# A change to a kernel

A Trainium2 kernel in Tile for eight cores. Each change is traced through the code before it is run; then its result is given, and at the end why.

## The inputs

From the reference program:

~~~python
kernel_name = 'mk_seq_postln_d1_jaxref_r8_c85992'
~~~

The reference program's inputs, by name, type and shape, before any split over the cores:

~~~text
L0_attn_h: bfloat16 [4, 1024, 128]
L0_attn_ln_w: bfloat16 [2, 128]
L0_attn_ln_b: bfloat16 [2, 128]
L0_attn_Wk: bfloat16 [2, 128, 128]
L0_attn_Wv: bfloat16 [2, 128, 128]
L0_attn_Wr: bfloat16 [2, 128, 128]
L0_attn_Wo: bfloat16 [2, 128, 128]
L0_ffn_router_w: bfloat16 [128, 8]
L0_ffn_router_b: bfloat16 [8]
L0_ffn_w_c_fc: bfloat16 [8, 128, 512]
L0_ffn_b_c_fc: bfloat16 [8, 1, 512]
L0_ffn_w_gate: bfloat16 [8, 128, 512]
L0_ffn_b_gate: bfloat16 [8, 1, 512]
L0_ffn_w_c_proj: bfloat16 [8, 512, 128]
L0_ffn_b_c_proj: bfloat16 [8, 1, 128]
~~~

## The kernel

This version passes the check below. Parts that the changes do not touch are left out, as marked.

~~~python
import numpy as np
import concourse.bass as bass
import concourse.tile as tile
from concourse import mybir
from concourse.replica_groups import get_cc_xor_peer_info
F32 = mybir.dt.float32
F16 = mybir.dt.float16
BF16 = mybir.dt.bfloat16
ALU = mybir.AluOpType
ACTF = mybir.ActivationFunctionType
AX = mybir.AxisListType
ENG = mybir.EngineType
NE = 4
CAP = 307
CP = 308
SP_ = 384
D = 128
CH = 256
NCH = 2
NT = 8
def input_shard_spec():
    batch = ("core_a", "core_b")
    return {
        "L0_attn_h": (batch, "hbm", None),
        "L0_ffn_w_c_fc": ("hbm", None, None),
        "L0_ffn_b_c_fc": ("hbm", None, None),
        "L0_ffn_w_gate": ("hbm", None, None),
        "L0_ffn_b_gate": ("hbm", None, None),
        "L0_ffn_w_c_proj": ("hbm", None, None),
        "L0_ffn_b_c_proj": ("hbm", None, None),
    }
class Env:
    pass
def kernel(tc, ins, outs):
# ... lines 35 to 37 left out
    with (
        tc.sbuf_pool(name="const", bufs=1) as cp,
        tc.sbuf_pool(name="work", bufs=3) as wp,
        tc.tile_pool(name="dram", bufs=1, space=bass.MemoryType.DRAM) as dp,
    ):
        g.cp, g.wp, g.dp = cp, wp, dp
# ... lines 44 to 47 left out
            with tc.psum_pool(name="ps2", bufs=1, reuse_waits="tile") as pp:
                _moe(tc, nc, cc, g, pp)
def _load(tc, nc, ins, g):
    cp = g.cp
    nc.scalar.preload_act_table_set("silu_and_others")
    hb = g.hb = cp.tile([128, NCH, 2, D], BF16, name="hb")
    hsrc = ins["L0_attn_h"][0].rearrange("(c p j) d -> p c j d", c=NCH, p=128)
    nc.sync.dma_start(out=hb[:], in_=hsrc)
    w_raw = g.w_raw = cp.tile([128, 4, 2, D], BF16, name="w_raw")
    def wload(eng, k, nm):
        eng.dma_start(out=w_raw[:, k], in_=ins[nm].rearrange("l e d -> e l d"))
    vec = g.vec = cp.tile([4, D], BF16, name="vec")
    fvec = g.fvec = cp.tile([32, D], BF16, name="fvec")
    wload(nc.scalar, 1, "L0_attn_Wv")
    wload(nc.sync, 0, "L0_attn_Wk")
    nc.sync.dma_start(out=vec[0:2], in_=ins["L0_attn_ln_w"][:, :])
    wload(nc.scalar, 2, "L0_attn_Wr")
    nc.sync.dma_start(out=vec[2:4], in_=ins["L0_attn_ln_b"][:, :])
    wload(nc.sync, 3, "L0_attn_Wo")
    nc.sync.dma_start(out=fvec[0:16], in_=ins["L0_ffn_b_c_fc"].rearrange("e o (t p) -> (e o t) p", p=128))
    nc.sync.dma_start(out=fvec[16:32], in_=ins["L0_ffn_b_gate"].rearrange("e o (t p) -> (e o t) p", p=128))
    rw = cp.tile([128, 8], BF16, name="rw")
    rb = g.rb = cp.tile([128, 8], BF16, name="rb")
    nc.sync.dma_start(out=rw[:], in_=ins["L0_ffn_router_w"][:, :])
    nc.sync.dma_start(out=rb[:], in_=ins["L0_ffn_router_b"][:].partition_broadcast(128))
    pid_s = nc.sync.partition_id()
    h4 = (pid_s % 2) * 4
    rwl = g.rwl = cp.tile([128, 2, NE], BF16, name="rwl")
    rbl = g.rbl = cp.tile([128, 2, NE], BF16, name="rbl")
    wfc = g.wfc = cp.tile([128, NE, 512], BF16, name="wfc")
    wga = g.wga = cp.tile([128, NE, 512], BF16, name="wga")
    wpr = g.wpr = cp.tile([128, NE, 4, D], BF16, name="wpr")
    nc.sync.dma_start(out=wga[:], in_=ins["L0_ffn_w_gate"].rearrange("e c h -> c e h"))
    nc.sync.dma_start(out=wfc[:], in_=ins["L0_ffn_w_c_fc"].rearrange("e c h -> c e h"))
    nc.sync.dma_start(out=wpr[:], in_=ins["L0_ffn_w_c_proj"].rearrange("e (t p) c -> p e t c", p=128))
    for k, o4 in enumerate((h4, 4 - h4)):
        nc.sync.dma_start(out=rwl[:, k], in_=ins["L0_ffn_router_w"][:, bass.ds(o4, 4)])
        nc.sync.dma_start(out=rbl[:, k], in_=ins["L0_ffn_router_b"][bass.ds(o4, 4)].partition_broadcast(128))
    bpr = g.bpr = cp.tile([128, NE, D], BF16, name="bpr")
    pin = g.pin = tc.keep_in_program_order
    g.carry = [cp.tile([128, 1], F32, name="carry%d" % l) for l in range(2)]
    for l in range(2):
        nc.gpsimd.memset(g.carry[l][:], 0.0)
    identf = g.identf = cp.tile([128, 128], F32, name="identf")
    nc.gpsimd.memset(identf[:], 0.0)
    nc.gpsimd.affine_select(out=identf[:], in_=identf[:], compare_op=ALU.not_equal, fill=1.0, base=0,
                            pattern=[[-1, 128]], channel_multiplier=1)
    identb = g.identb = cp.tile([128, 128], BF16, name="identb")
    nc.gpsimd.memset(identb[:], 0.0)
    nc.gpsimd.affine_select(out=identb[:], in_=identb[:], compare_op=ALU.not_equal, fill=1.0, base=0,
                            pattern=[[-1, 128]], channel_multiplier=1)
    zf = g.zf = cp.tile([128, 512], BF16, name="zf")
    g.zf_ins = pin(nc.vector.memset(zf[:], 0.0))
    mhalf = g.mhalf = cp.tile([128, 2], F32, name="mhalf")
    pin(nc.vector.memset(mhalf[:], -0.5))
    decay = g.decay = cp.tile([128, CH], F32, name="decay")
    pin(nc.vector.memset(decay[:], 0.95))
    zero = g.zero = cp.tile([128, CH], F32, name="zero")
    pin(nc.vector.memset(zero[:], 0.0))
    dk = g.dk = cp.tile([128, 2 * CH], F32, name="dk")
    for c in range(2):
        pin(nc.vector.tensor_tensor_scan(dk[:, c * CH:(c + 1) * CH], decay[:], zero[:],
                                         dk[:, c * CH - 1:c * CH] if c else 1.0, ALU.mult, ALU.add))
    identh = g.identh = cp.tile([128, 128], F16, name="identh")
    nc.gpsimd.tensor_copy(identh[:], identf[:])
    nc.gpsimd.memset(bpr[:], 0.0)
    ones = g.ones = cp.tile([128, 128], BF16, name="ones")
    lows = g.lows = cp.tile([128, 128], BF16, name="lows")
    sel4 = g.sel4 = cp.tile([128, NE, 128], BF16, name="sel4")
    rsel = g.rsel = cp.tile([128, 3, 128], BF16, name="rsel")
    nc.gpsimd.memset(ones[:], 1.0)
    nc.gpsimd.memset(lows[:], 0.0)
    g.lgp = cp.tile([128, NT, 8], F32, name="lgp")
    g.x1r = cp.tile([128, 4, D], BF16, name="x1r")
    g.recv1 = cp.tile([128, 2, 2 * D], BF16, name="recv1")
    g.recv2 = [cp.tile([128, 8, 2 * D], BF16, name="recv2_%d" % c) for c in range(2)]
    g.shared = [g.carry[0][:], g.carry[1][:], g.lgp[:], g.x1r[:], g.recv1[:], g.recv2[0][:], g.recv2[1][:]]
    nc.sync.dma_start(out=bpr[0:1], in_=ins["L0_ffn_b_c_proj"].rearrange("e o c -> o e c"))
    g.rw = rw
def _weights(tc, nc, g, psT, psW, pin, fill):
    cp, identb, w_raw = g.cp, g.identb, g.w_raw
    wT = g.wT = cp.tile([128, 3, 2, D], BF16, name="wT")
    woT = g.woT = cp.tile([128, 2, D], F32, name="woT")
    cols = g.cols = cp.tile([128, 4], F32, name="cols")
    colb = cp.tile([128, 2], BF16, name="colb")
    cb = g.cb = cp.tile([128, 6], F32, name="cb")
    pw = psW("pw", (128, 1024), BF16)
    for k in (1, 0, 2):
        for l in range(2):
            nc.tensor.transpose(pw[:, (k * 2 + l) * 128:(k * 2 + l + 1) * 128], w_raw[:, k, l], identb[:])
    pwv = pw[:, 0:768].rearrange("p (k l d) -> p k l d", k=3, l=2)
    pin(nc.vector.tensor_copy(wT[:, :, 0], pwv[:, :, 0]))
    g.w1_copy = lambda: nc.scalar.activation(wT[:, :, 1], pwv[:, :, 1], ACTF.Copy)
    pv = g.pv
    nc.tensor.transpose(pv[:, 0:4], g.vec[:], identb[0:4, 0:4])
    pin(nc.vector.tensor_copy(cols[:], pv[:, 0:4]))
    pin(nc.vector.tensor_copy(colb[:], pv[:, 2:4]))
    po = psW("pwo", (128, 1024), BF16)
    for l in range(2):
        nc.tensor.transpose(po[:, l * 128:(l + 1) * 128], w_raw[:, 3, l], identb[:])
    g.wo_copy = lambda: nc.scalar.activation(woT[:], po[:, 0:256].rearrange("p (l d) -> p l d", l=2), ACTF.Copy)
    pc = psT("pc")
    def bias_cols(l):
        for k in range(3):
            nc.tensor.matmul(pc[:, l * 3 + k:l * 3 + k + 1], lhsT=wT[:, k, l], rhs=colb[:, l:l + 1], start=True, stop=True)
        for k, f in enumerate((1.0, 0.025, 0.5)):
            pin(nc.vector.tensor_scalar(cb[:, k * 2 + l:k * 2 + l + 1], pc[:, l * 3 + k:l * 3 + k + 1], f, None, ALU.mult))
    g.bias_cols = bias_cols
def _late_consts(tc, nc, g):
    cp, lows, sel4, rsel = g.cp, g.lows, g.sel4, g.rsel
    P = nc.gpsimd
    P.memset(sel4[:], 0.0)
    P.memset(rsel[:], 0.0)
    P.affine_select(out=lows[:], in_=lows[:], compare_op=ALU.is_gt, fill=-1.0, base=0, pattern=[[1, 128]],
                    channel_multiplier=-1)
    iot = g.iot = cp.tile([128, CP], F16, name="iot")
    P.iota(iot[:], pattern=[[1, CP]], base=0, channel_multiplier=0, allow_small_or_imprecise_dtypes=True)
    for e in range(NE):
        row = 50 if e % 2 == 0 else 114
        P.affine_select(out=sel4[:, e, e:e + 1], in_=sel4[:, e, e:e + 1], compare_op=ALU.not_equal, fill=1.0, base=-row,
                        pattern=[[0, 1]], channel_multiplier=1)
    sidx = g.sidx = cp.tile([128, 5], F32, name="sidx")
    P.iota(sidx[:, 0:3], pattern=[[128, 3]], base=0, channel_multiplier=1, allow_small_or_imprecise_dtypes=True)
    P.iota(sidx[:, 3:5], pattern=[[128, 2]], base=64, channel_multiplier=1, allow_small_or_imprecise_dtypes=True)
    P.iota(sidx[64:128, 2:3], pattern=[[0, 1]], base=0, channel_multiplier=1, allow_small_or_imprecise_dtypes=True)
    rmask = g.rmask = cp.tile([128, NE, 8], BF16, name="rmask")
    P.memset(rmask[:], 1.0)
    P.memset(rmask[:, :, 0:1], 0.0)
    P.memset(rsel[0:1, 0], 1.0)
    P.memset(rsel[0:1, 1, 0:64], 1.0)
    P.memset(rsel[0:1, 2, 64:128], 1.0)
    g.a = []
    for e in range(NE):
        a = cp.tile([128, 4, SP_], BF16, name="a%d" % e)
        if e % 2:
            P.memset(a[:, :, 0:64], 0.0)
            P.memset(a[:, :, 64 + CAP:SP_], 0.0)
        else:
            P.memset(a[:, :, CAP:SP_], 0.0)
        g.a.append(a)
def _gate_consts(tc, nc, g):
    cp, P = g.cp, nc.gpsimd
    low = -1e30
    msk = cp.tile([128, 2, 2, 5, 8], F32, name="msk")
# ... lines 192 to 194 left out
        for pr in range(2):
# ... lines 196 to 199 left out
    gc = g.gc = cp.tile([128, 2, 2, 5, 8], F32, name="gc")
    rb = g.rbl[:].rearrange("p k e -> p (k e)").unsqueeze(1).to_broadcast([128, 20, 8])
    P.tensor_tensor(gc[:].rearrange("p v q t e -> p (v q t) e"), msk[:].rearrange("p v q t e -> p (v q t) e"), rb, ALU.add)
    gT16 = g.gT16 = cp.tile([128, 2, 512], F16, name="gT16")
    P.memset(gT16[:], 0.0)
def _ln_stats(tc, nc, wp, srcs, g, bufs=4, fills=(0, 0, 0)):
    n = len(srcs)
    st = wp.tile([128, n, 6], F32, name="st", bufs=bufs)
    mv = wp.tile([128, n, 2], F32, name="mv", bufs=bufs)
    ve = wp.tile([128, n], F32, name="ve", bufs=bufs)
    rs = wp.tile([128, n], F32, name="rs", bufs=bufs)
    nm = wp.tile([128, n], F32, name="nm", bufs=bufs)
    pin = tc.keep_in_program_order
    for i in range(n):
        k = pin(nc.vector.bn_stats(st[:, i], srcs[i]))
    if fills[0]:
        g.fill(k, fills[0])
    for i in range(n):
        pin(nc.vector.bn_aggr(mv[:, i], st[:, i]))
    k = pin(nc.vector.tensor_scalar(ve[:], mv[:, :, 1], 1e-5, None, ALU.add))
    if fills[1]:
        g.fill(k, fills[1])
    nc.gpsimd.tensor_tensor(rs[:], ve[:], g.mhalf[:], ALU.pow)
    def finish():
        k = finish.nm = pin(nc.vector.scalar_tensor_tensor(nm[:], mv[:, :, 0], -1.0, rs[:], ALU.mult, ALU.mult))
        if fills[2]:
            g.fill(k, fills[2])
        return rs, nm
    finish.rs, finish.ve = rs, k
    return finish
def _mix(tc, nc, cc, g, pp):
    cp, wp = g.cp, g.wp
    hb, identf, identb, decay, dk = g.hb, g.identf, g.identb, g.decay, g.dk
    def psT(name, shape=(128, 512), dt=F32):
        return pp.tile(list(shape), dt, name=name, tag="T", bufs=3)
    def psK(name, shape=(128, 512), dt=F32):
        return pp.tile(list(shape), dt, name=name, tag="K", bufs=2)
    def psW(name, shape=(128, 512), dt=F32):
        return pp.tile(list(shape), dt, name=name, tag="W", bufs=2)
    pin = g.pin
    F = pp.tile([128, 512], F32, name="F", tag="F", bufs=1)
    def fill(after, n):
        for _ in range(n):
            m = nc.tensor.matmul(F[:], lhsT=g.zf[:, 0:128], rhs=g.zf[:], start=True, stop=True)
            tc.add_manual_dep(m.ins, after.ins.name, mybir.DependencyInfo(mybir.DependencyClass.Sync,
                                                                         mybir.DependencyReason.DATA), reason="fill")
            pin(m)
    g.fill = fill
    fill(g.zf_ins, 10)
    x1f = g.x1f = cp.tile([128, 4, D], F32, name="x1f")
    x1b = g.x1b = cp.tile([128, 4, D], BF16, name="x1b")
    X1 = [None] * NCH
    V = nc.vector
    def stats(l, c):
        src = hb[:, c] if l == 0 else X1[c]
        return _ln_stats(tc, nc, wp, [src[:, j] for j in range(2)], g, fills=(2, 1, 0) if l else (0, 0, 0))
    def normed(l, c, fin):
        src = hb[:, c] if l == 0 else X1[c]
        rs, nm = fin()
        xn = wp.tile([128, 2, D], F32, name="xn")
        nc.scalar.activation(xn[:, 0], src[:, 0], ACTF.Identity, bias=nm[:, 0:1], scale=rs[:, 0:1])
        pin(V.tensor_scalar(xn[:, 1], src[:, 1], rs[:, 1:2], nm[:, 1:2], ALU.mult, ALU.add))
        pt = psT("pt")
        ptv = pt[:, 0:CH].rearrange("d (p j) -> d j p", j=2)
        for j in range(2):
            nc.tensor.transpose(ptv[:, j], xn[:, j], identf[:])
        return pt
    def kvr(l, c, pt):
        hi = wp.tile([128, CH], F16, name="hi")
        lo = wp.tile([128, CH], F16, name="lo")
# ... lines 270 to 272 left out
        dst = [pk[:, 0:CH], pk[:, CH:2 * CH], pt[:, CH:2 * CH]]
# ... lines 274 to 277 left out
        nc.tensor.matmul(dst[2], lhsT=wT[:, 2, l], rhs=hi[:], start=True, stop=False, skip_group_check=True)
        nc.tensor.matmul(dst[2], lhsT=wT[:, 2, l], rhs=lo[:], start=False, stop=True, skip_group_check=True)
        return dst
    def value(l, pv):
        vs = wp.tile([128, CH], F32, name="vs")
        pin(nc.scalar.activation(vs[:], pv, ACTF.Identity, bias=cb[:, 2 + l:3 + l], scale=0.025))
        return vs
    def gate(l, c, pr):
        tn = wp.tile([128, CH], F32, name="tn")
        pin(nc.scalar.activation(tn[:], pr, ACTF.Tanh, bias=cb[:, 4 + l:5 + l], scale=0.5))
        th = wp.tile([128, CH], F32, name="th")
        pin(nc.scalar.activation(th[:], tn[:], ACTF.Copy, bias=1.0))
        q = wp.tile([128, CH], F32, name="q", bufs=4)
        nc.gpsimd.tensor_tensor(q[:], th[:], dk[:, c * CH:(c + 1) * CH], ALU.mult)
        return th, q
    def prod(l, k, vs):
        kv = wp.tile([128, CH], F32, name="kv")
        g.last = pin(V.scalar_tensor_tensor(kv[:], k, cb[:, l:l + 1], vs[:], ALU.add, ALU.mult))
        return kv
    def scan(kv, S_prev):
        S = wp.tile([128, CH], F32, name="S", bufs=4)
        init = 0.0 if S_prev is None else S_prev[:, CH - 1:CH]
        g.last = pin(V.tensor_tensor_scan(S[:], decay[:, 0:CH], kv[:], init, ALU.mult, ALU.add))
        return S
    def gated(th, S):
        y0 = wp.tile([128, CH], F32, name="y0", bufs=4)
        g.last = pin(V.tensor_tensor(y0[:], th[:], S[:], ALU.mult))
        return y0
    def back(l, c, y0, q):
        y = wp.tile([128, CH], F32, name="y")
        pin(V.scalar_tensor_tensor(y[:], q[:], g.carry[l][:], y0[:], ALU.mult, ALU.add))
        yv = y[:].rearrange("e (p j) -> e j p", j=2)
        W = psW("W")
# ... lines 311 to 314 left out
        x = wp.tile([128, 2, D], F32, name="x", tag="x%d" % l, bufs=3)
# ... lines 316 to 318 left out
    def carry(l, S):
        for arm in tc.SwitchCoreId([ENG.Pool]):
            r = arm.logical % 8
            peer = get_cc_xor_peer_info(arm.logical, 1, node_id_4=arm.node_id_4)
            if r % 2 == 0:
                cc.remote_dma(g.carry[l][:], S[:, CH - 1:CH], remote_sem=cc.sems[l], pid=peer.peer_pid,
                              routing_id=peer.peer_routing_id, dma_engine_mask=peer.peer_dma_mask)
            else:
                cc.wait_inc(cc.sems[l], bin(peer.peer_dma_mask).count("1"), acquire=[g.carry[l][:]])
    g.pv = psT("pv", (128, 1024), BF16)
    fin = [stats(0, c) for c in range(NCH)]
    for l in range(2):
        pt = [normed(l, c, fin[c]) for c in range(NCH)]
# ... lines 332 to 356 left out
        W = [back(l, c, *yq[c]) for c in range(NCH)]
# ... lines 358 to 363 left out
    fcols = g.fcols = cp.tile([128, 32], F32, name="fcols")
# ... lines 365 to 369 left out
    rwc = cp.tile([128, 8], F32, name="rwc")
    sw = cp.tile([128, 8], F32, name="sw")
# ... lines 372 to 379 left out
    for c in range(NCH):
        x = W[c][0]
        pt = psT("pt1")
        for j in range(2):
            nc.tensor.transpose(pt[:, j * 128:(j + 1) * 128], x[:, j], identf[:])
        xT = wp.tile([128, 2, D], F32, name="xT")
# ... lines 386 to 400 left out
    def swap(sem, pairs, acquire):
        for arm in tc.SwitchCoreId([ENG.Pool]):
            peer = get_cc_xor_peer_info(arm.logical, 1, node_id_4=arm.node_id_4)
            dst, src = pairs(arm.logical % 2)
            cc.remote_dma(dst, src, remote_sem=sem, pid=peer.peer_pid, routing_id=peer.peer_routing_id,
                          dma_engine_mask=peer.peer_dma_mask)
            cc.wait_inc(sem, bin(peer.peer_dma_mask).count("1"), acquire=acquire)
    def own(h):
        v = g.lgp[:, 4 * h:4 * h + 4].rearrange("p i e -> p (i e)")
        return v, v
# ... lines 411 to 416 left out
def _moe(tc, nc, cc, g, pp):
    cp, wp, dp = g.cp, g.wp, g.dp
    lgp, identh, x1f, fcols = g.lgp, g.identh, g.x1f, g.fcols
    x1b = [g.x1r[:, i] for i in range(4)] + [g.x1b[:, i] for i in range(4)]
    def psA(name, shape=(128, 512), dt=F32):
        return pp.tile(list(shape), dt, name=name, tag="A", bufs=3)
    def psB(name, shape=(128, 512), dt=F32):
        return pp.tile(list(shape), dt, name=name, tag="B", bufs=3)
    O = [pp.tile([128, 4, D], F32, name="O%d" % h, tag="O%d" % h, bufs=1) for h in range(2)]
    def fill(after, n):
        for _ in range(n):
            m = nc.tensor.matmul(O[0][:], lhsT=g.zf[:, 0:128], rhs=g.zf[:], start=True, stop=False, skip_group_check=True)
            tc.add_manual_dep(m.ins, after.ins.name, mybir.DependencyInfo(mybir.DependencyClass.Sync,
                                                                         mybir.DependencyReason.DATA), reason="fill")
            pin(m)
    pin = g.pin
    V = nc.vector
    def small(shape, name, dt=F32):
        return cp.tile([128, *shape], dt, name=name)
# ... lines 436 to 445 left out
    for h in range(1, 2):
        pin(nc.tensor.matmul(O[h][:], lhsT=g.zf[:, 0:128], rhs=g.hb[:], start=True, stop=False, skip_group_check=True))
    nc.vector.tensor_tensor(oh1[:], lgp[:], bc(m1[:]), ALU.is_equal)
    nc.vector.scalar_tensor_tensor(lg2[:], oh1[:], -1e30, lgp[:], ALU.mult, ALU.add)
    nc.vector.tensor_tensor(oh[:, 0], lgp[:, :, bass.ds(hv4, NE)], bc4(m1[:]), ALU.is_equal)
    nc.vector.tensor_reduce(m2[:], lg2[:], AX.X, ALU.max)
    nc.vector.tensor_tensor(oh[:, 1], lg2[:, :, bass.ds(hv4, NE)], bc4(m2[:]), ALU.is_equal)
    psb = small([NE, 8], "psb", BF16)
    ohq = oh[:].rearrange("p k (c j) e -> p (k c) j e", j=2)
    nc.vector.tensor_tensor(psb[:].rearrange("p e q -> p q e"), ohq[:, :, 0], ohq[:, :, 1], ALU.add)
    pi = small([NE, 8], "pi", BF16)
    nc.vector.tensor_tensor_scan(pi[:].rearrange("p e q -> p (e q)"), g.rmask[:].rearrange("p e q -> p (e q)"),
                                 psb[:].rearrange("p e q -> p (e q)"), 0.0, ALU.mult, ALU.add)
    pb = psB("pbase")
    pin(nc.tensor.matmul(pb[:, 0:32], lhsT=g.lows[:], rhs=psb[:].rearrange("p e q -> p (e q)"), start=True, stop=False))
    nc.tensor.matmul(pb[:, 0:32], lhsT=g.ones[:], rhs=pi[:].rearrange("p e q -> p (e q)"), start=False, stop=True)
    cm = small([8, 2, NE], "cm")
    base = pb[:, 0:32].rearrange("p (e q) -> p q e", q=8)
    ohv = ohq
    k = nc.vector.scalar_tensor_tensor(cm[:, :, 0], base, 1.0, ohv[:, :, 0], ALU.add, ALU.mult)
    b2 = small([8, NE], "b2")
    nc.vector.scalar_tensor_tensor(b2[:], base, 1.0, ohv[:, :, 0], ALU.add, ALU.add)
    nc.vector.tensor_tensor(cm[:, :, 1], b2[:], ohv[:, :, 1], ALU.mult)
    fill(k, 4)
    posd = small([NT, NE], "posd")
    cmg = cm[:].rearrange("p (k c) j e -> p k (c j) e", k=2)
    for s in range(2):
        w = bass.ds(4 - hv4 if s == 0 else hv4, 4)
        nc.vector.scalar_tensor_tensor(posd[:, 4 * s:4 * s + 4], cmg[:, 0, w], -1.0, cmg[:, 1, w], ALU.add, ALU.add)
    pg = small([NE, NT], "pg", F16)
    nc.vector.tensor_copy(pg[:].rearrange("p e i -> p i e"), posd[:])
    drow = dp.tile([2, NE, 2, 512], F16, name="drow")
    def rows(q, src):
        pt = psB("prow", (32, 1024), F16)
        nc.tensor.transpose(pt[:, 0:128], src[:].rearrange("p e i -> p (e i)"), identh[:])
        sb = cp.tile([32, 128], F16, name="row%d" % q)
        pin(nc.scalar.activation(sb[:], pt[:, 0:128], ACTF.Copy))
        nc.sync.dma_start(out=drow[q].rearrange("e h (i p) -> (e h i) p", p=128), in_=sb[:])
    pos = cp.tile([128, NE, 2, 512], F16, name="pos")
    def positions():
        rows(0, pg)
        for pr in range(2):
            src = drow[0, 2 * pr:2 * pr + 2].rearrange("e h t -> e (h t)")
            nc.sync.dma_start(out=pos[:, 2 * pr:2 * pr + 2].rearrange("p e s t -> p e (s t)"), in_=src.partition_broadcast(128))
    gT = cp.tile([128, 2, 512], BF16, name="gT")
    dm = small([NT], "dm")
    pth = small([NT], "pth")
    p12 = small([2, NT], "p12")
    g12 = small([2, NT, NE], "g12")
    gbf = small([NT, NE], "gbf")
    gov = small([NE, NT], "gov", F16)
    def over_a():
        pin(V.tensor_tensor(dm[:], m1[:], m2[:], ALU.subtract))
        pin(nc.scalar.activation(pth[:], dm[:], ACTF.Tanh, scale=0.5))
    def over_b():
        pin(V.tensor_scalar(p12[:, 0], pth[:], 0.5, 0.5, ALU.mult, ALU.add))
        pin(V.tensor_scalar(p12[:, 1], pth[:], -0.5, 0.5, ALU.mult, ALU.add))
    def over_c():
        pin(V.tensor_tensor(g12[:].rearrange("p k i e -> p (k i) e"), oh[:].rearrange("p k i e -> p (k i) e"),
                            p12[:].rearrange("p k i -> p (k i)").unsqueeze(2).to_broadcast([128, 2 * NT, NE]), ALU.mult))
    def over_d():
        for s in range(2):
            w = bass.ds(4 - hv4 if s == 0 else hv4, 4)
            pin(V.tensor_tensor(gbf[:, 4 * s:4 * s + 4], g12[:, 0, w], g12[:, 1, w], ALU.add))
    def over_e():
        pin(V.scalar_tensor_tensor(gov[:].rearrange("p e i -> p i e"), posd[:], float(CAP) - 0.5, gbf[:], ALU.is_gt, ALU.mult))
        rows(1, gov)
        nc.sync.dma_start(out=g.gT16[0:4], in_=drow[1])
        nc.gpsimd.tensor_copy(gT[:], g.gT16[:])
    Sm = cp.tile([128, NE, NT, CP], BF16, name="Sm")
    xd = cp.tile([128, NE, SP_], BF16, name="xd")
    P = cp.tile([128, 2, 5, 2, 512], BF16, name="P")
    gs = cp.tile([128, 2, 5], F32, name="gs")
    for e in range(NE):
        if e % 2:
            nc.gpsimd.memset(xd[:, e, 0:64], 0.0)
            nc.gpsimd.memset(xd[:, e, 64 + CAP:SP_], 0.0)
        else:
            nc.gpsimd.memset(xd[:, e, CAP:SP_], 0.0)
    def onehot(e, i, eng=None):
        x = (eng or V).tensor_scalar(Sm[:, e, i], g.iot[:], posd[:, i, e:e + 1], None, ALU.is_equal)
        if eng is None:
            pin(x)
    acc = {}
    def dispatch(e, i):
        if i == 0:
            acc[e] = psB("acc")
        nc.tensor.matmul(acc[e][:, 0:CAP], lhsT=x1b[i], rhs=Sm[:, e, i, 0:CAP], start=(i == 0), stop=(i == NT - 1))
    def dispatched(e):
        off = 64 * (e % 2)
        pin(nc.scalar.activation(xd[:, e, off:off + CAP], acc[e][:, 0:CAP], ACTF.Copy))
    us = {}
    def hidden(n):
        e, t = divmod(n, 4)
        off = 64 * (e % 2)
        pga = psA("pga")
        ph = psA("ph")
        nc.tensor.matmul(pga[:, 0:CAP], lhsT=g.wga[:, e, t * 128:(t + 1) * 128], rhs=xd[:, e, off:off + CAP], start=True, stop=True)
        nc.tensor.matmul(ph[:, 0:CAP], lhsT=g.wfc[:, e, t * 128:(t + 1) * 128], rhs=xd[:, e, off:off + CAP], start=True, stop=True)
        gsb = wp.tile([128, CP], F32, name="gsb")
        pin(nc.scalar.activation(gsb[:, 0:CAP], pga[:, 0:CAP], ACTF.Identity, bias=fcols[:, 16 + n:17 + n]))
        u = us[n] = wp.tile([128, CP], F32, name="u")
        pin(V.scalar_tensor_tensor(u[:, 0:CAP], ph[:, 0:CAP], fcols[:, n:n + 1], gsb[:, 0:CAP], ALU.add, ALU.mult))
    def silu(n):
        e, t = divmod(n, 4)
        off = 64 * (e % 2)
        pin(nc.scalar.activation(g.a[e][:, t, off:off + CAP], us[n][:, 0:CAP], ACTF.Silu))
    sg = {}
    def gates_a(pr):
        pgs = psB("pgs")
        parts = (((0, 0),), ((0, 1),), ((0, 2), (1, 0)), ((1, 1),), ((1, 2),))
        for ti, part in enumerate(parts):
            for n, (eo, ch) in enumerate(part):
                nc.tensor.matmul(pgs[:, ti * 8:ti * 8 + 8], lhsT=xd[:, 2 * pr + eo, ch * 128:(ch + 1) * 128],
                                 rhs=g.rwl[:].rearrange("p k e -> p (k e)"), start=(n == 0), stop=(n == len(part) - 1))
        zb = wp.tile([128, 2, 5, 8], F32, name="zb")
        pin(V.tensor_tensor(zb[:].rearrange("p v t e -> p v (t e)"), pgs[:, 0:40].unsqueeze(1).to_broadcast([128, 2, 40]),
                            g.gc[:, :, pr].rearrange("p v t e -> p v (t e)"), ALU.add))
        sg[pr] = zb
    def gates_b(pr):
        mx = wp.tile([128, 2, 5], F32, name="mx")
        pin(V.tensor_reduce(mx[:], sg[pr][:], AX.X, ALU.max))
        sg[pr] = mx
    def gates_c(pr):
        df = wp.tile([128, 5], F32, name="df")
        pin(V.tensor_tensor(df[:], sg[pr][:, 0], sg[pr][:, 1], ALU.subtract))
        tg = wp.tile([128, 5], F32, name="tg")
        pin(nc.scalar.activation(tg[:], df[:], ACTF.Tanh, scale=0.5))
        sg[pr] = tg
    def gates_d(pr):
        pin(V.tensor_scalar(gs[:, pr], sg[pr][:], 0.5, 0.5, ALU.mult, ALU.add))
    prow = ((0, 0, 128, 0), (1, 0, 128, 0), (2, 0, 64, 0), (2, 64, 128, 1), (3, 0, 128, 1), (4, 0, 128, 1))
    def pbuild(pr, k, eng=None):
        ti, r0, r1, eo = prow[k]
        x = (eng or V).tensor_scalar(P[r0:r1, pr, ti], pos[r0:r1, 2 * pr + eo], g.sidx[r0:r1, ti:ti + 1],
                                     gs[r0:r1, pr, ti:ti + 1], ALU.is_equal, ALU.mult)
        if eng is None:
            pin(x)
    v = lambda p, i: p[:, i * 128:(i + 1) * 128]
    o = [cp.tile([128, 5, D], BF16, name="o%d" % pr) for pr in range(2)]
    po = {}
    def project(e, t):
        pr, odd = divmod(e, 2)
        if not odd and t == 0:
            po[pr] = (psB("po1"), psB("po2"))
        po1, po2 = po[pr]
        tiles = ((v(po2, 0), 2, False), (v(po2, 1), 0, False), (v(po2, 2), 0, False)) if odd else \
            ((v(po1, 0), 0, True), (v(po1, 1), 0, False), (v(po2, 0), 1, True))
        if t == 0:
            for dst, sel, fresh in tiles:
                pin(nc.tensor.matmul(dst, lhsT=g.rsel[:, sel], rhs=g.bpr[:, e], start=fresh, stop=False, skip_group_check=True))
        for n, (dst, sel, fresh) in enumerate(tiles):
            nc.tensor.matmul(dst, lhsT=g.a[e][:, t, n * 128:(n + 1) * 128], rhs=g.wpr[:, e, t], start=False,
                             stop=(t == 3), skip_group_check=True)
    def projected(e):
        pr, odd = divmod(e, 2)
        po1, po2 = po[pr]
        if odd:
            pin(nc.scalar.activation(o[pr][:, 2:5], po2[:, 0:384].rearrange("p (c d) -> p c d", c=3), ACTF.Copy))
        else:
            pin(nc.scalar.activation(o[pr][:, 0:2], po1[:, 0:256].rearrange("p (c d) -> p c d", c=2), ACTF.Copy))
    def combine(pr, tiles, halves=(0, 1)):
        for s in halves:
            for i in range(4):
                for ti in tiles:
                    nc.tensor.matmul(O[s][:, i], lhsT=P[:, pr, ti, s, i * 128:(i + 1) * 128], rhs=o[pr][:, ti], start=False,
                                     stop=False, skip_group_check=True)
    for i in range(NT):
        onehot(3, i, nc.gpsimd)
    for i in range(NT):
        onehot(0, i)
        dispatch(0, i)
        if i == 0:
            pin(V.tensor_copy(pg[:].rearrange("p e i -> p i e"), posd[:]))
            positions()
    for i in range(NT):
        onehot(1, i)
    dispatched(0)
    for n in range(16):
        hidden(n)
        if n:
            silu(n - 1)
        if n == 0:
            for i in range(NT):
                dispatch(1, i)
        if n < 4:
            for i in (2 * n, 2 * n + 1):
                onehot(2, i)
                dispatch(2, i)
        if n == 1:
            dispatched(1)
        if n == 3:
            gates_a(0)
            over_a()
        if n == 4:
            gates_b(0)
            over_b()
        if n == 5:
            gates_c(0)
            over_c()
        if n == 6:
            dispatched(2)
            gates_d(0)
            over_d()
            pbuild(0, 0)
            pbuild(0, 4, nc.gpsimd)
            pbuild(0, 5, nc.gpsimd)
        if 5 <= n < 9:
            dispatch(3, 2 * (n - 5))
            dispatch(3, 2 * (n - 5) + 1)
        if n in (7, 8, 9):
            pbuild(0, n - 6)
        if 5 <= n < 9:
            project(0, n - 5)
        if n == 9:
            dispatched(3)
            projected(0)
            over_e()
            project(1, 0)
            project(1, 1)
        if n == 10:
            gates_a(1)
            project(1, 2)
            project(1, 3)
            combine(0, (0, 1))
        if n == 11:
            projected(1)
            gates_b(1)
            gates_c(1)
        if n == 12:
            gates_d(1)
            pbuild(1, 4, nc.gpsimd)
            pbuild(1, 5, nc.gpsimd)
            pbuild(1, 0)
        if n == 13:
            pbuild(1, 1)
            combine(0, (2, 3, 4))
            for t in range(4):
                project(2, t)
        if n == 14:
            pbuild(1, 2)
        if n == 15:
            projected(2)
            pbuild(1, 3)
            combine(1, (0, 1))
            for t in range(3):
                project(3, t)
    silu(15)
    project(3, 3)
    projected(3)
    p8 = psB("p8")
    for e in range(NE):
        nc.tensor.matmul(p8[:, 0:D], lhsT=g.sel4[:, e], rhs=o[e // 2][:, 2 if e % 2 == 0 else 4], start=(e == 0),
                         stop=(e == NE - 1))
    r8 = cp.tile([128, D], BF16, name="r8")
    nc.scalar.activation(r8[:], p8[:, 0:D], ACTF.Copy)
    for s in range(2):
        combine(1, (2, 3, 4), (s,))
        for i in range(4):
            nc.tensor.matmul(O[s][:, i], lhsT=gT[:, s, i * 128:(i + 1) * 128], rhs=r8[:], start=False, stop=True,
                             skip_group_check=True)
    pb16 = cp.tile([128, 512], BF16, name="pb16")
    Of = [O[h][:].rearrange("p i d -> p (i d)") for h in range(2)]
    nc.scalar.activation(pb16[:], Of[0], ACTF.Copy)
    x1h = x1f[:].rearrange("p i d -> p (i d)")
    t1 = cp.tile([128, 2, 256], F32, name="t1")
    for c in range(2):
        nc.vector.tensor_tensor(t1[:, c], Of[1][:, c * 256:(c + 1) * 256], x1h[:, c * 256:(c + 1) * 256], ALU.add)
    s1 = cc.sems[4]
    for arm in tc.SwitchCoreId([ENG.Pool]):
        peer = get_cc_xor_peer_info(arm.logical, 1, node_id_4=arm.node_id_4)
        cc.remote_dma(g.recv1[:].rearrange("p c f -> p (c f)"), pb16[:], remote_sem=s1, pid=peer.peer_pid,
                      routing_id=peer.peer_routing_id, dma_engine_mask=peer.peer_dma_mask)
        cc.wait_inc(s1, bin(peer.peer_dma_mask).count("1"), acquire=[g.recv1[:]])
    of = g.out.rearrange("b (h c p j) d -> c p (b h) (j d)", h=2, c=2, p=128)
    yo = [cp.tile([128, 2, D], BF16, name="yo%d" % c) for c in range(2)]
    zs, fin = [], []
    for c in range(2):
        z = cp.tile([128, 2, D], F32, name="z%d" % c)
        tc.keep_in_program_order(nc.vector.tensor_tensor(z[:].rearrange("p j d -> p (j d)"), t1[:, c], g.recv1[:, c], ALU.add))
        fin.append(_ln_stats(tc, nc, wp, [z[:, j] for j in range(2)], g))
        zs.append(z)
    for c in range(2):
        rs, nm = fin[c]()
        nc.scalar.activation(yo[c][:, 0], zs[c][:, 0], ACTF.Identity, bias=nm[:, 0:1], scale=rs[:, 0:1])
        nc.vector.tensor_scalar(yo[c][:, 1], zs[c][:, 1], rs[:, 1:2], nm[:, 1:2], ALU.mult, ALU.add)
    for c in range(2):
        for arm in tc.SwitchCoreId([ENG.Pool, ENG.SP, ENG.Activation]):
            r = arm.logical % 8
            tot = 0
            if r:
                peer = get_cc_xor_peer_info(arm.logical, r, node_id_4=arm.node_id_4)
                cc.remote_dma(g.recv2[c][:, r], yo[c][:].rearrange("p j d -> p (j d)"), remote_sem=cc.sems[5 + c],
                              pid=peer.peer_pid, routing_id=peer.peer_routing_id, dma_engine_mask=peer.peer_dma_mask)
            else:
                nc.scalar.dma_start(out=of[c, :, 0], in_=yo[c][:].rearrange("p j d -> p (j d)"))
                for q in range(1, 8):
# ... lines 743 to 747 left out
~~~

## The check

Each version is built for the chip and then run in the instruction-level simulator with its race detector on. The run must end, and the outputs must be finite and agree with the reference within bounds. A version can fail by a data race, a semaphore race, a deadlock, NaN or inf, wrong values, a read of memory that it has not written, or a refusal by the build. The simulator fills memory that was never written with NaN and refuses most reads of bytes that still belong to an earlier tile. Tile gives a tile its slot at its first write; tiles of one tag take their slots in the order in which the code first writes them, while other ready work may be reordered; a deadlock over slots is found when the kernel is built.

## Change 1, to the kernel above

~~~diff
--- before.py
+++ after.py
@@ -83,7 +83,8 @@
     for k, o4 in enumerate((h4, 4 - h4)):
         nc.sync.dma_start(out=rwl[:, k], in_=ins["L0_ffn_router_w"][:, bass.ds(o4, 4)])
         nc.sync.dma_start(out=rbl[:, k], in_=ins["L0_ffn_router_b"][bass.ds(o4, 4)].partition_broadcast(128))
-    bpr = g.bpr = cp.tile([128, NE, D], BF16, name="bpr")
+    bpr = g.bpr = cp.tile([128, D], BF16, name="bpr")
+    gT = g.gT = cp.tile([128, 2, 512], BF16, name="gT")
     pin = g.pin = tc.keep_in_program_order
     g.carry = [cp.tile([128, 1], F32, name="carry%d" % l) for l in range(2)]
     for l in range(2):
@@ -114,7 +115,6 @@
     ones = g.ones = cp.tile([128, 128], BF16, name="ones")
     lows = g.lows = cp.tile([128, 128], BF16, name="lows")
     sel4 = g.sel4 = cp.tile([128, NE, 128], BF16, name="sel4")
-    rsel = g.rsel = cp.tile([128, 3, 128], BF16, name="rsel")
     nc.gpsimd.memset(ones[:], 1.0)
     nc.gpsimd.memset(lows[:], 0.0)
     g.lgp = cp.tile([128, NT, 8], F32, name="lgp")
@@ -122,7 +122,7 @@
     g.recv1 = cp.tile([128, 2, 2 * D], BF16, name="recv1")
     g.recv2 = [cp.tile([128, 8, 2 * D], BF16, name="recv2_%d" % c) for c in range(2)]
     g.shared = [g.carry[0][:], g.carry[1][:], g.lgp[:], g.x1r[:], g.recv1[:], g.recv2[0][:], g.recv2[1][:]]
-    nc.sync.dma_start(out=bpr[0:1], in_=ins["L0_ffn_b_c_proj"].rearrange("e o c -> o e c"))
+    nc.sync.dma_start(out=bpr[4:8], in_=ins["L0_ffn_b_c_proj"].rearrange("e o c -> (e o) c"))
     g.rw = rw
 def _weights(tc, nc, g, psT, psW, pin, fill):
     cp, identb, w_raw = g.cp, g.identb, g.w_raw
@@ -154,10 +154,9 @@
             pin(nc.vector.tensor_scalar(cb[:, k * 2 + l:k * 2 + l + 1], pc[:, l * 3 + k:l * 3 + k + 1], f, None, ALU.mult))
     g.bias_cols = bias_cols
 def _late_consts(tc, nc, g):
-    cp, lows, sel4, rsel = g.cp, g.lows, g.sel4, g.rsel
+    cp, lows, sel4 = g.cp, g.lows, g.sel4
     P = nc.gpsimd
     P.memset(sel4[:], 0.0)
-    P.memset(rsel[:], 0.0)
     P.affine_select(out=lows[:], in_=lows[:], compare_op=ALU.is_gt, fill=-1.0, base=0, pattern=[[1, 128]],
                     channel_multiplier=-1)
     iot = g.iot = cp.tile([128, CP], F16, name="iot")
@@ -170,12 +169,13 @@
     P.iota(sidx[:, 0:3], pattern=[[128, 3]], base=0, channel_multiplier=1, allow_small_or_imprecise_dtypes=True)
     P.iota(sidx[:, 3:5], pattern=[[128, 2]], base=64, channel_multiplier=1, allow_small_or_imprecise_dtypes=True)
     P.iota(sidx[64:128, 2:3], pattern=[[0, 1]], base=0, channel_multiplier=1, allow_small_or_imprecise_dtypes=True)
+    P.affine_select(out=sidx[0:64, 2:3], in_=sidx[0:64, 2:3], compare_op=ALU.is_gt, fill=-7.0, base=CAP - 256,
+                    pattern=[[0, 1]], channel_multiplier=-1)
+    P.affine_select(out=sidx[:, 4:5], in_=sidx[:, 4:5], compare_op=ALU.is_gt, fill=-7.0, base=CAP - 192,
+                    pattern=[[0, 1]], channel_multiplier=-1)
     rmask = g.rmask = cp.tile([128, NE, 8], BF16, name="rmask")
     P.memset(rmask[:], 1.0)
     P.memset(rmask[:, :, 0:1], 0.0)
-    P.memset(rsel[0:1, 0], 1.0)
-    P.memset(rsel[0:1, 1, 0:64], 1.0)
-    P.memset(rsel[0:1, 2, 64:128], 1.0)
     g.a = []
     for e in range(NE):
         a = cp.tile([128, 4, SP_], BF16, name="a%d" % e)
@@ -200,8 +200,7 @@
     gc = g.gc = cp.tile([128, 2, 2, 5, 8], F32, name="gc")
     rb = g.rbl[:].rearrange("p k e -> p (k e)").unsqueeze(1).to_broadcast([128, 20, 8])
     P.tensor_tensor(gc[:].rearrange("p v q t e -> p (v q t) e"), msk[:].rearrange("p v q t e -> p (v q t) e"), rb, ALU.add)
-    gT16 = g.gT16 = cp.tile([128, 2, 512], F16, name="gT16")
-    P.memset(gT16[:], 0.0)
+    P.memset(g.gT[:], 0.0)
 def _ln_stats(tc, nc, wp, srcs, g, bufs=4, fills=(0, 0, 0)):
     n = len(srcs)
     st = wp.tile([128, n, 6], F32, name="st", bufs=bufs)
@@ -474,26 +473,26 @@
         nc.vector.scalar_tensor_tensor(posd[:, 4 * s:4 * s + 4], cmg[:, 0, w], -1.0, cmg[:, 1, w], ALU.add, ALU.add)
     pg = small([NE, NT], "pg", F16)
     nc.vector.tensor_copy(pg[:].rearrange("p e i -> p i e"), posd[:])
-    drow = dp.tile([2, NE, 2, 512], F16, name="drow")
-    def rows(q, src):
-        pt = psB("prow", (32, 1024), F16)
-        nc.tensor.transpose(pt[:, 0:128], src[:].rearrange("p e i -> p (e i)"), identh[:])
-        sb = cp.tile([32, 128], F16, name="row%d" % q)
+    drow = dp.tile([NE, 2, 512], F16, name="drow")
+    grow = dp.tile([2, NE, 2, 512], BF16, name="grow")
+    def rows(dst, src, ident, n, dt, name):
+        pt = psB("prow", (n, 1024), dt)
+        pin(nc.tensor.transpose(pt[:, 0:128], src, ident))
+        sb = cp.tile([n, 128], dt, name=name)
         pin(nc.scalar.activation(sb[:], pt[:, 0:128], ACTF.Copy))
-        nc.sync.dma_start(out=drow[q].rearrange("e h (i p) -> (e h i) p", p=128), in_=sb[:])
+        nc.sync.dma_start(out=dst, in_=sb[:])
     pos = cp.tile([128, NE, 2, 512], F16, name="pos")
     def positions():
-        rows(0, pg)
+        rows(drow.rearrange("e h (i p) -> (e h i) p", p=128), pg[:].rearrange("p e i -> p (e i)"), identh[:], 32, F16, "prw")
         for pr in range(2):
-            src = drow[0, 2 * pr:2 * pr + 2].rearrange("e h t -> e (h t)")
+            src = drow[2 * pr:2 * pr + 2].rearrange("e h t -> e (h t)")
             nc.sync.dma_start(out=pos[:, 2 * pr:2 * pr + 2].rearrange("p e s t -> p e (s t)"), in_=src.partition_broadcast(128))
-    gT = cp.tile([128, 2, 512], BF16, name="gT")
+    gT = g.gT
     dm = small([NT], "dm")
     pth = small([NT], "pth")
     p12 = small([2, NT], "p12")
     g12 = small([2, NT, NE], "g12")
-    gbf = small([NT, NE], "gbf")
-    gov = small([NE, NT], "gov", F16)
+    gg = small([2, NE, NT], "gg", BF16)
     def over_a():
         pin(V.tensor_tensor(dm[:], m1[:], m2[:], ALU.subtract))
         pin(nc.scalar.activation(pth[:], dm[:], ACTF.Tanh, scale=0.5))
@@ -506,12 +505,12 @@
     def over_d():
         for s in range(2):
             w = bass.ds(4 - hv4 if s == 0 else hv4, 4)
-            pin(V.tensor_tensor(gbf[:, 4 * s:4 * s + 4], g12[:, 0, w], g12[:, 1, w], ALU.add))
+            pin(V.tensor_tensor(gg[:, 1, :, 4 * s:4 * s + 4].rearrange("p e i -> p i e"), g12[:, 0, w], g12[:, 1, w], ALU.add))
     def over_e():
-        pin(V.scalar_tensor_tensor(gov[:].rearrange("p e i -> p i e"), posd[:], float(CAP) - 0.5, gbf[:], ALU.is_gt, ALU.mult))
-        rows(1, gov)
-        nc.sync.dma_start(out=g.gT16[0:4], in_=drow[1])
-        nc.gpsimd.tensor_copy(gT[:], g.gT16[:])
+        pin(V.scalar_tensor_tensor(gg[:, 0], posd[:].rearrange("p i e -> p e i"), float(CAP) - 0.5, gg[:, 1], ALU.is_gt, ALU.mult))
+    def over_f():
+        rows(grow.rearrange("q e h (i p) -> (q e h i) p", p=128), gg[:].rearrange("p q e i -> p (q e i)"), g.identb[:], 64, BF16, "grw")
+        nc.sync.dma_start(out=gT[0:8], in_=grow.rearrange("q e h t -> (q e) h t"))
     Sm = cp.tile([128, NE, NT, CP], BF16, name="Sm")
     xd = cp.tile([128, NE, SP_], BF16, name="xd")
     P = cp.tile([128, 2, 5, 2, 512], BF16, name="P")
@@ -530,7 +529,7 @@
     def dispatch(e, i):
         if i == 0:
             acc[e] = psB("acc")
-        nc.tensor.matmul(acc[e][:, 0:CAP], lhsT=x1b[i], rhs=Sm[:, e, i, 0:CAP], start=(i == 0), stop=(i == NT - 1))
+        pin(nc.tensor.matmul(acc[e][:, 0:CAP], lhsT=x1b[i], rhs=Sm[:, e, i, 0:CAP], start=(i == 0), stop=(i == NT - 1)))
     def dispatched(e):
         off = 64 * (e % 2)
         pin(nc.scalar.activation(xd[:, e, off:off + CAP], acc[e][:, 0:CAP], ACTF.Copy))
@@ -540,8 +539,8 @@
         off = 64 * (e % 2)
         pga = psA("pga")
         ph = psA("ph")
-        nc.tensor.matmul(pga[:, 0:CAP], lhsT=g.wga[:, e, t * 128:(t + 1) * 128], rhs=xd[:, e, off:off + CAP], start=True, stop=True)
-        nc.tensor.matmul(ph[:, 0:CAP], lhsT=g.wfc[:, e, t * 128:(t + 1) * 128], rhs=xd[:, e, off:off + CAP], start=True, stop=True)
+        pin(nc.tensor.matmul(pga[:, 0:CAP], lhsT=g.wga[:, e, t * 128:(t + 1) * 128], rhs=xd[:, e, off:off + CAP], start=True, stop=True))
+        pin(nc.tensor.matmul(ph[:, 0:CAP], lhsT=g.wfc[:, e, t * 128:(t + 1) * 128], rhs=xd[:, e, off:off + CAP], start=True, stop=True))
         gsb = wp.tile([128, CP], F32, name="gsb")
         pin(nc.scalar.activation(gsb[:, 0:CAP], pga[:, 0:CAP], ACTF.Identity, bias=fcols[:, 16 + n:17 + n]))
         u = us[n] = wp.tile([128, CP], F32, name="u")
@@ -556,8 +555,8 @@
         parts = (((0, 0),), ((0, 1),), ((0, 2), (1, 0)), ((1, 1),), ((1, 2),))
         for ti, part in enumerate(parts):
             for n, (eo, ch) in enumerate(part):
-                nc.tensor.matmul(pgs[:, ti * 8:ti * 8 + 8], lhsT=xd[:, 2 * pr + eo, ch * 128:(ch + 1) * 128],
-                                 rhs=g.rwl[:].rearrange("p k e -> p (k e)"), start=(n == 0), stop=(n == len(part) - 1))
+                pin(nc.tensor.matmul(pgs[:, ti * 8:ti * 8 + 8], lhsT=xd[:, 2 * pr + eo, ch * 128:(ch + 1) * 128],
+                                     rhs=g.rwl[:].rearrange("p k e -> p (k e)"), start=(n == 0), stop=(n == len(part) - 1)))
         zb = wp.tile([128, 2, 5, 8], F32, name="zb")
         pin(V.tensor_tensor(zb[:].rearrange("p v t e -> p v (t e)"), pgs[:, 0:40].unsqueeze(1).to_broadcast([128, 2, 40]),
                             g.gc[:, :, pr].rearrange("p v t e -> p v (t e)"), ALU.add))
@@ -569,6 +568,9 @@
     def gates_c(pr):
         df = wp.tile([128, 5], F32, name="df")
         pin(V.tensor_tensor(df[:], sg[pr][:, 0], sg[pr][:, 1], ALU.subtract))
+        sg[pr] = df
+    def gates_t(pr):
+        df = sg[pr]
         tg = wp.tile([128, 5], F32, name="tg")
         pin(nc.scalar.activation(tg[:], df[:], ACTF.Tanh, scale=0.5))
         sg[pr] = tg
@@ -589,14 +591,11 @@
         if not odd and t == 0:
             po[pr] = (psB("po1"), psB("po2"))
         po1, po2 = po[pr]
-        tiles = ((v(po2, 0), 2, False), (v(po2, 1), 0, False), (v(po2, 2), 0, False)) if odd else \
-            ((v(po1, 0), 0, True), (v(po1, 1), 0, False), (v(po2, 0), 1, True))
-        if t == 0:
-            for dst, sel, fresh in tiles:
-                pin(nc.tensor.matmul(dst, lhsT=g.rsel[:, sel], rhs=g.bpr[:, e], start=fresh, stop=False, skip_group_check=True))
-        for n, (dst, sel, fresh) in enumerate(tiles):
-            nc.tensor.matmul(dst, lhsT=g.a[e][:, t, n * 128:(n + 1) * 128], rhs=g.wpr[:, e, t], start=False,
-                             stop=(t == 3), skip_group_check=True)
+        tiles = ((v(po2, 0), False), (v(po2, 1), False), (v(po2, 2), False)) if odd else \
+            ((v(po1, 0), True), (v(po1, 1), False), (v(po2, 0), True))
+        for n, (dst, first) in enumerate(tiles):
+            pin(nc.tensor.matmul(dst, lhsT=g.a[e][:, t, n * 128:(n + 1) * 128], rhs=g.wpr[:, e, t], start=first and t == 0,
+                                 stop=(t == 3), skip_group_check=True))
     def projected(e):
         pr, odd = divmod(e, 2)
         po1, po2 = po[pr]
@@ -608,8 +607,8 @@
         for s in halves:
             for i in range(4):
                 for ti in tiles:
-                    nc.tensor.matmul(O[s][:, i], lhsT=P[:, pr, ti, s, i * 128:(i + 1) * 128], rhs=o[pr][:, ti], start=False,
-                                     stop=False, skip_group_check=True)
+                    pin(nc.tensor.matmul(O[s][:, i], lhsT=P[:, pr, ti, s, i * 128:(i + 1) * 128], rhs=o[pr][:, ti], start=False,
+                                         stop=False, skip_group_check=True))
     for i in range(NT):
         onehot(3, i, nc.gpsimd)
     for i in range(NT):
@@ -617,76 +616,93 @@
         dispatch(0, i)
         if i == 0:
             pin(V.tensor_copy(pg[:].rearrange("p e i -> p i e"), posd[:]))
+        if i == 1:
             positions()
+    over_a()
     for i in range(NT):
         onehot(1, i)
+    for i in range(5):
+        dispatch(1, i)
     dispatched(0)
     for n in range(16):
         hidden(n)
         if n:
             silu(n - 1)
+        if n < 4:
+            onehot(2, 2 * n)
+            onehot(2, 2 * n + 1)
         if n == 0:
-            for i in range(NT):
+            for i in range(5, NT):
                 dispatch(1, i)
-        if n < 4:
-            for i in (2 * n, 2 * n + 1):
-                onehot(2, i)
-                dispatch(2, i)
-        if n == 1:
+        if n == 2:
             dispatched(1)
+        if 2 <= n < 6:
+            dispatch(2, 2 * (n - 2))
+            dispatch(2, 2 * (n - 2) + 1)
+        if 5 <= n < 9:
+            dispatch(3, 2 * (n - 5))
+            dispatch(3, 2 * (n - 5) + 1)
         if n == 3:
             gates_a(0)
-            over_a()
         if n == 4:
             gates_b(0)
             over_b()
+            gates_c(0)
         if n == 5:
-            gates_c(0)
+            gates_t(0)
             over_c()
+            gates_d(0)
+            pbuild(0, 4, nc.gpsimd)
+            pbuild(0, 5, nc.gpsimd)
         if n == 6:
             dispatched(2)
-            gates_d(0)
             over_d()
-            pbuild(0, 0)
-            pbuild(0, 4, nc.gpsimd)
-            pbuild(0, 5, nc.gpsimd)
-        if 5 <= n < 9:
-            dispatch(3, 2 * (n - 5))
-            dispatch(3, 2 * (n - 5) + 1)
-        if n in (7, 8, 9):
+        if 6 <= n < 10:
             pbuild(0, n - 6)
-        if 5 <= n < 9:
-            project(0, n - 5)
+        if n == 6:
+            project(0, 0)
+            project(0, 1)
+        if n == 7:
+            over_e()
+            project(0, 2)
+        if n == 8:
+            project(0, 3)
         if n == 9:
             dispatched(3)
             projected(0)
-            over_e()
             project(1, 0)
             project(1, 1)
+            combine(0, (0,))
         if n == 10:
+            over_f()
             gates_a(1)
+            gates_b(1)
             project(1, 2)
+            combine(0, (1,))
+        if n == 11:
+            gates_c(1)
             project(1, 3)
-            combine(0, (0, 1))
-        if n == 11:
-            projected(1)
-            gates_b(1)
-            gates_c(1)
         if n == 12:
+            gates_t(1)
             gates_d(1)
-            pbuild(1, 4, nc.gpsimd)
             pbuild(1, 5, nc.gpsimd)
             pbuild(1, 0)
+            projected(1)
+            project(2, 0)
+            combine(0, (2,))
         if n == 13:
             pbuild(1, 1)
-            combine(0, (2, 3, 4))
-            for t in range(4):
-                project(2, t)
+            project(2, 1)
+            project(2, 2)
+            combine(0, (3,))
         if n == 14:
             pbuild(1, 2)
+            project(2, 3)
+            combine(0, (4,))
         if n == 15:
             projected(2)
             pbuild(1, 3)
+            pbuild(1, 4)
             combine(1, (0, 1))
             for t in range(3):
                 project(3, t)
@@ -695,18 +711,19 @@
     projected(3)
     p8 = psB("p8")
     for e in range(NE):
-        nc.tensor.matmul(p8[:, 0:D], lhsT=g.sel4[:, e], rhs=o[e // 2][:, 2 if e % 2 == 0 else 4], start=(e == 0),
-                         stop=(e == NE - 1))
+        pin(nc.tensor.matmul(p8[:, 0:D], lhsT=g.sel4[:, e], rhs=o[e // 2][:, 2 if e % 2 == 0 else 4], start=(e == 0),
+                             stop=(e == NE - 1)))
     r8 = cp.tile([128, D], BF16, name="r8")
-    nc.scalar.activation(r8[:], p8[:, 0:D], ACTF.Copy)
+    pin(V.tensor_tensor(r8[:], p8[:, 0:D], g.bpr[:], ALU.add))
     for s in range(2):
         combine(1, (2, 3, 4), (s,))
         for i in range(4):
-            nc.tensor.matmul(O[s][:, i], lhsT=gT[:, s, i * 128:(i + 1) * 128], rhs=r8[:], start=False, stop=True,
-                             skip_group_check=True)
+            pin(nc.tensor.matmul(O[s][:, i], lhsT=gT[:, s, i * 128:(i + 1) * 128], rhs=r8[:], start=False, stop=True,
+                                 skip_group_check=True))
     pb16 = cp.tile([128, 512], BF16, name="pb16")
     Of = [O[h][:].rearrange("p i d -> p (i d)") for h in range(2)]
-    nc.scalar.activation(pb16[:], Of[0], ACTF.Copy)
+    nc.scalar.activation(pb16[:, 0:256], Of[0][:, 0:256], ACTF.Copy)
+    pin(V.tensor_copy(pb16[:, 256:512], Of[0][:, 256:512]))
     x1h = x1f[:].rearrange("p i d -> p (i d)")
     t1 = cp.tile([128, 2, 256], F32, name="t1")
     for c in range(2):
~~~

### Trace

1. The diff in order.
 - `_load`: `bpr` shrinks to [128, D]; `gT` [128,2,512] BF16 moves here; `rsel` goes; the bias DMA now writes `bpr[4:8]`.
 - `_late_consts`: `rsel` memsets go; two `affine_select` calls edit `sidx` columns 2 and 4.
 - `_gate_consts`: `gT16` goes; `g.gT` is zeroed.
 - `_moe` rows: `drow` loses an axis, `grow` [2,4,2,512] BF16 is new, `rows` takes more arguments, `gg` [128,2,4,8] BF16 replaces `gbf` and `gov`, and `over_f` is split off.
 - PE: dispatch, hidden, gates, project, combine and p8 matmuls become pinned; bias matmuls leave `project`.
 - Schedule: dispatch, gates, projects and combines move; `gates_t` is split off.
 - Tail: `r8` becomes a DVE add with `bpr`; `pb16` is split between ACT and DVE.

2. Bias path. Does each selected token still receive gate × bias once? `gg[:, 1]` holds the gate of every (expert, token), overflow or not; `gg[:, 0]` holds it only where `posd` > 306.5. After `over_f`, `gT` rows 0..3 are overflow gates and 4..7 all gates. `p8` puts slot 306's output of expert e in row e, without bias now, and zero in rows 4..127. `bpr` is zero except rows 4..7. So `r8` rows 0..3 are the outputs and 4..7 the biases. A token within capacity gets P·o plus gate·bias; an overflow token gets gate·r8[e] plus gate·bias. The sum is the old one.

3. Do all rows of `bpr` and `gT` have a writer? `nc.gpsimd.memset(bpr[:], 0.0)` stays and stands before the DMA in `_load`. `P.memset(g.gT[:], 0.0)` covers 128 rows before the DMA to `gT[0:8]`; the call site is left out, but `gc` from the same function is needed too. Covered.

4. `sidx`. Column 2, rows 0..63, holds 256+p; the select keeps it while 51−p > 0, so p = 0..50, slots 256..306. Column 4 holds 192+p, kept for p < 115, slots 192..306. The others become −7; an unselected `posd` is −1, so −7 never matches. Rows 64..127 of column 2 (slots 0..63 of the odd expert) are untouched. The `sel4` rows 50 and 114 are the last kept rows. Consistent.

5. Shapes of the row path. `gg` flattened is (q e i), 64 columns; the transpose gives [64,128] into a (64,1024) BF16 tile, 2048 bytes, one bank, with input, identity and output all BF16. Row q·32+e·8+i matches `(q e h i)` with i = 4h+i'. `gT[0:8]` is [8,2,512], as is `"(q e) h t"`. For `drow`, 32 rows likewise. In `over_d`, the output slice viewed as p i e is [128,4,4], as `g12[:, 0, w]` is. `drow.rearrange` and `grow.rearrange` are called on the tiles without an index, where other printed tiles are indexed first; whether the tile offers that method is not shown. A doubt remains, no fault.

6. PSUM flags of `project`. With the bias matmuls gone, t=0 of the even expert starts `po1` part 0 and `po2` part 0 with `start=True`; `po1` part 1 follows with start False. The PSUM page of the Trainium skill says a first_mm clears the bits of the whole 2 KiB bank and a later matmul overwrites where the bit is clear. So part 1 overwrites, then t=1..3 add. The odd expert at t=0 adds to `po2` part 0 and overwrites parts 1 and 2, whose bits are clear. Every output covers 128 partitions, so no quadrant is half written. PE order is pinned, and the even t=0 comes first. Closed.

7. Slots of tag B (3), in first-write order: pbase, acc0, prow, acc1, acc2, pgs0, acc3, po1, po2, prow, pgs1, po1, po2, p8.
 - acc1 takes pbase's slot, read out by `cm` and `b2`.
 - acc2 at n=2 follows `dispatched(0)` and the prow copy.
 - n=3: pgs0, with acc2 live and `dispatched(1)` done at n=2.
 - n=5: acc3, with acc2 live; pgs0 is read by zb at n=3.
 - n=6: `dispatched(2)` precedes `project(0, 0)`, so acc3, po1 and po2 make exactly three.
 - n=10: acc3 and po1 are released at n=9; prow and pgs1 join po2, three again.
 - n=12: pgs1 and prow have been read, and `projected(1)` precedes `project(2, 0)`.
 - p8: po1 is free after `projected(2)`.
 No slot waits on a later instruction.

8. Pinned order against producers. Does any pinned instruction stand before what it needs?
 - Dispatch 1: 0..4 before the loop, 5..7 at n=0, `dispatched(1)` at n=2, `hidden(4)` at n=4.
 - Dispatch 2: onehots at n=0..3, matmuls at n=2..5, copied at n=6, `hidden(8)` at n=8.
 - Dispatch 3: n=5..8, copied at n=9, `hidden(12)` at n=12.
 - `project(0, 0)` at n=6 needs silu(0); `project(1, 3)` at n=11 needs silu(7) from n=8; `project(2, 3)` at n=14 needs silu(11) from n=12; `project(3, 2)` at n=15 needs silu(14), issued earlier in that trip.
 - `combine(0, (0,))` at n=9 follows `projected(0)` and pbuild(0,0) of n=6; tile 2 at n=12 follows `projected(1)` and pbuilds 2 and 3 from n=8 and 9; tiles 3 and 4 follow the gpsimd pbuilds of n=5.
 - `combine(1, (0, 1))` at n=15 follows `projected(2)` and pbuilds of n=12 and 13; ti 3 for pair 1 is pbuild 4 at n=15, before the final combine.
 All backward.

9. Gates. `gates_b`, `gates_c`, `gates_t`, `gates_d` keep the chain zb, mx, df, tg through `sg[pr]`; pair 0 finishes at n=5, before pbuild(0,4). Pair 1 finishes at n=12, before pbuild(1,5). `over_a` before the loop feeds `over_b` at n=4, `over_c` at n=5, `over_d` at n=6, `over_e` at n=7 and `over_f` at n=10.

10. Tail. `r8` has one PSUM input and one SBUF input on VectorE, within the PSUM page's limit of one PSUM tensor input. `pb16` is filled by ACT on columns 0..255 and DVE on 256..511, both reading bank O[0]; that page counts two reading engines on one bank as a collision. Tile orders same-bank accesses of two engines within a tensor, so the halves serialize; the remote DMA reads the full `pb16` after both. O[0] accumulation onto the zeros of `fill` is unchanged.

11. Weighing. No step led to a failure. The riskiest new access is the two-engine read of O[0], closed by bank dependency tracking; next is the tight trio acc3, po1, po2 at n=6, closed by `dispatched(2)` preceding `project(0, 0)`. The unindexed `drow.rearrange` leaves a small chance of a build refusal. The forecast is a pass.

Verdict before the run: it passes the check (chance of passing: 84 in 100).

### Result

The version passed the check.

## Why change 1 passed

A near version deadlocked:

~~~text
concourse.bass_interp.DeadlockException: Deadlock detected!
Tile prow_3924 (needed by I-3925, InstMatmult from kernel.py::480) is waiting for a slot of tag 'B' of pool 'ps2' (bufs=3); all of that tag's slots are held by acc_3864, po1_3888, po2_3889.
If the tiles on a line above must be live at the same time, raise bufs= for their tag or give some of them another tag.
Core 0, ins I-3927, InstActivation from kernel.py::482 deadlocked waiting for instruction I-3925, InstMatmult from kernel.py::480 to complete in instruction I-3927
Core 0, ins I-3928, InstDMACopy from kernel.py::483 deadlocked waiting for instruction I-3927, InstActivation from kernel.py::482 to complete in instruction I-3928
[cut]
~~~

From that version to this one:

~~~diff
--- before.py
+++ after.py
@@ -667,5 +667,4 @@
             project(0, 2)
         if n == 8:
-            over_f()
             project(0, 3)
         if n == 9:
@@ -676,4 +675,5 @@
             combine(0, (0,))
         if n == 10:
+            over_f()
             gates_a(1)
             gates_b(1)
~~~

The tightest place is tag "B" of pool `ps2`, which has `bufs=3`. The rule comes from the message: a tile waits for a slot while three others hold that tag. In `n == 6`, `project(0, 0)` first writes `po1` and `po2` while `acc` of expert 3 is filling, so all three slots are taken. They stay taken until `n == 9`, where `dispatched(3)` reads that `acc` and `projected(0)` reads `po1`.

Here `over_f()` stands in `n == 10`, after both reads. Its `prow` and then `pgs` of `gates_a(1)` take the two freed slots, and `po2` keeps the third.

The near version called `over_f()` in `n == 8`. Its message says `prow_3924` waits while the slots "are held by acc_3864, po1_3888, po2_3889". The last matmuls into `acc`, `dispatch(3, 6)` and `dispatch(3, 7)`, stand earlier in `n == 8`; its reader `dispatched(3)`, the last matmuls into `po1` in `project(0, 3)` and their reader `projected(0)` came later in the code. The transpose in `rows` is pinned, as are the dispatch and project matmuls and the ACT copies. Likely the pinned order closes the cycle: `prow`'s transpose and copy precede the work that would free a slot. The message shows the chain from `prow` to its copy and DMA; the rest is cut.

The trace in hindsight. Step 7 decided it: it lists the tag's tiles, counts `acc3`, `po1`, `po2` as exactly three at n=6, and places `prow` after the releases of n=9.

Step 7's list holds: pbase, acc0, prow, acc1, acc2, pgs0, acc3, po1, po2, prow, pgs1, po1, po2, p8. Step 2's "The sum is the old one" is not settled by the printed code: the old bias matmuls also wrote the rows of slots 307 to 319, which the old `sidx` still matched, so an overflow token there took the bias through `P` as well as through `r8`, unless the lines of `_gate_consts` left out make its `gs` zero.

Step 11 ranked the two-engine read of O[0] first and the trio second; the near version failed at that trio. The pass settles step 5's doubt over `drow.rearrange` for the build. Step 3 leans on the unseen call site of `_gate_consts`. Collision on the chip in step 10 is not run.

To carry over. When a helper that takes a PSUM slot moves within a pinned schedule, list the tiles of its tag live at the new place and check that the readers freeing a slot stand earlier in the code.
